# A change to a kernel

A Trainium2 kernel in raw Bass. Each change is traced through the code before it is run; then its result is given, and at the end why.

## The inputs

From the reference program:

~~~python
kernel_name = 'mk_vit_tower_d1_tok_img768_r4_e5d518'
~~~

The reference program's inputs, by name, type and shape:

~~~text
x: float32 [16, 2, 128, 128]
L0_tok_proj_w: float32 [192, 512]
L0_tok_proj_b: float32 [192]
L0_tok_pos_emb: float32 [1, 64, 192]
L0_attn_in_proj_w: float32 [768, 192]
L0_attn_conv_w: float32 [384, 1, 4]
L0_attn_conv_b: float32 [384]
L0_attn_x_proj_w: float32 [80, 384]
L0_attn_dt_proj_w: float32 [384, 48]
L0_attn_dt_proj_b: float32 [384]
L0_attn_A_log: float32 [384, 16]
L0_attn_D: float32 [384]
L0_attn_out_proj_w: float32 [192, 384]
L0_attn_alpha: float32 [384]
L0_attn_feature_gating: float32 [384]
L0_ffn_gate_w: float32 [8, 192]
L0_ffn_w1: float32 [8, 512, 192]
L0_ffn_w2: float32 [8, 192, 512]
L0_ffn_w3: float32 [8, 512, 192]
L0_ffn_ws1: float32 [512, 192]
L0_ffn_ws2: float32 [192, 512]
L0_ffn_ws3: float32 [512, 192]
~~~

## The kernel

This version passes the check below. Parts that the changes do not touch are left out, as marked.

~~~python
import numpy as np
import concourse.bass as bass
import concourse.mybir as mybir
from concourse.alu_op_type import AluOpType as ALU
from contextlib import ExitStack
F32 = mybir.dt.float32
F32R = mybir.dt.float32r
I32 = mybir.dt.int32
U32 = mybir.dt.uint32
ACT = mybir.ActivationFunctionType
AX = mybir.AxisListType
B, C_IN, IMG, PATCH = 16, 2, 128, 16
S = (IMG // PATCH) ** 2
D = 192
DA, DB = 128, D - 128
PD = C_IN * PATCH * PATCH
PK = PD // 128
T = B * S
TT = T // 128
G = 2
GT = T // G
GB = B // G
TPG = TT // G
I = 384
IC = I // 128
N = 16
R = 48
K = 4
NQ = 4
NB = N // NQ
PAIRS = TPG // 2
SLICES = NB * PAIRS
UNIT = 2 * NQ * 128
# ... lines 34 to 39 stand in the diff
SLOT_TILES = (2 * T + E * 127) // 128
TILES = TT + SLOT_TILES
ROW = 2 * DA + 4
FIRST_EXPERT, WEIGHT, TOKEN = 2 * DA, 2 * DA + 1, 2 * DA + 3
EPS = 1e-5
PARAMS = K + 1 + 1 + N + 1 + 1 + 1
P_CW, P_CB, P_DTB, P_A, P_D, P_ALPHA, P_FG = 0, K, K + 1, K + 2, K + 2 + N, K + 3 + N, K + 4 + N
def program(nc, xT_d, projT_d, projb_d, pos_d, inT_d, par_d, xpT_d, dtT_d, outT_d, gateT_d, w13T_d, w2T_d, out_d):
    ctx = ExitStack()
    with ctx:
# ... lines 50 to 55 left out
        STAGE = 3
        front_at = -(-nc.sbuf_base // 32) * 32
        sb("front_memory", [128, 3584])
        at = [front_at]
        def place(name, shape, dt=F32):
            size = -(-4 * int(np.prod(shape[1:])) // 32) * 32
            t = nc.alloc_sbuf_tensor_at(name, shape, dt, offset=at[0])
            at[0] += size
            return t
# ... lines 65 to 67 left out
        xpT = place("xpT", [128, IC, XP])
# ... lines 69 to 72 left out
        at[0] = front_at
        raw = place("raw", [128, STAGE, 2 * HID])
        W13 = 3 * 2 * HID
        LATE = 37376
# ... lines 77 to 93 stand in the diff
        xs_low = place("xs_low", [128, 2, 2, 128], F32R)
        ysb = place("ysb", [128, 2, D])
# ... lines 96 to 103 left out
        par = sb("par", [128, IC, PARAMS])
        negA = sb("negA", [128, IC, N])
        diagD = sb("diagD", [128, IC, 128])
        outT = sb("outT", [128, IC, D])
        gateTa = sb("gateTa", [DA, E])
        gateTb = sb("gateTb", [DB, E])
        ident = sb("ident", [128, 128])
        ones = sb("ones", [128, 128])
        before = sb("before", [128, 128])
# ... lines 113 to 116 left out
        h0 = sb("h0", [128, TT, D])
        xn = sb("xn", [128, TT, ROW])
        stats = sb("stats", [128, TT, 6])
        mv = sb("mv", [128, TT, 2])
        veps = sb("veps", [128, TT])
        rstd = sb("rstd", [128, TT])
        xnT = sb("xnT", [128, 2, T])
        ssm_at = -(-nc.sbuf_base // 32) * 32
        ssm = sb("ssm", [XP, G, GT])
        at[0] = ssm_at
        lg = place("lg", [128, TT, E])
# ... lines 128 to 146 left out
        sg = sb("sg", [128, G, IC, GT])
# ... lines 148 to 150 left out
        at[0] = sg_at
# ... lines 152 to 154 left out
        assert at[0] <= sg_at + 4 * G * IC * GT
# ... lines 156 to 162 stand in the diff
        ld_pos = sem("ld_pos")
# ... lines 164 to 169 left out
        low_ok = sem("low_ok")
        ident_ok = sem("ident_ok")
# ... lines 172 to 177 left out
        aggr_ok = sem("aggr_ok")
# ... lines 179 to 181 left out
        xn_tr = sem("xn_tr")
        xnT_ok = sem("xnT_ok")
        in_mm = sem("in_mm")
        pads_ok = sem("pads_ok")
        hidden_ok = sem("hidden_ok")
        conv_ok = sem("conv_ok")
        h_ok = sem("h_ok")
# ... lines 189 to 193 left out
        bt_ok = sem("bt_ok")
        diag_pool = sem("diag_pool")
        diag_act = sem("diag_act")
        uT_mm = sem("uT_mm")
        uT_ok = sem("uT_ok")
        dt_mm = sem("dt_mm")
        dt_lin = sem("dt_lin")
        lnp_ok = sem("lnp_ok")
        expA_ok = sem("expA_ok")
        negA_ok = sem("negA_ok")
        diag_ok = sem("diag_ok")
        dt_ok = sem("dt_ok")
        u_ok = sem("u_ok")
        starts_ok = sem("starts_ok")
        decay_ok = sem("decay_ok")
        dbu_mm = sem("dbu_mm")
        scan_ok = sem("scan_ok")
        cs_ok = sem("cs_ok")
        nsum_mm = sem("nsum_mm")
        yT_ok = sem("yT_ok")
        ysum_mm = sem("ysum_mm")
        yevac = sem("yevac")
        y_ok = sem("y_ok")
        op_mm = sem("op_mm")
        h1_ok = sem("h1_ok")
        zero_ok = sem("zero_ok")
        zero_st = sem("zero_st")
# ... lines 221 to 244 left out
        token_ok = sem("token_ok")
# ... lines 246 to 252 stand in the diff
        def of_unit(n):
            return n // (IC * SLICES), n // SLICES % IC, n % SLICES
        def unit_banks(n):
            return ps[:, 2 * (n % 2):2 * (n % 2) + 2, :]
# ... lines 257 to 269 stand in the diff
            act.wait_ge(raw_ld[v % STAGE], raw_count(v))
            act.activation(w13[:, e, 2 * half, :], raw[:, v % STAGE, :], ACT.Copy).then_inc(high_ok, 1)
        def raw_count(v):
            return 16 * sum(1 + HALVES[x][1] for x in range(v % STAGE, v + 1, STAGE))
        def low_part(eng, v):
            e, half = HALVES[v]
            eng.wait_ge(high_ok, v + 1)
            wait(eng, low_ok, v)
            rows = slice(DB * half, 128)
            eng.tensor_tensor(w13[rows, e, 1 + half, :], raw[rows, v % STAGE, :],
                              w13[rows, e, 2 * half, :].bitcast(F32), ALU.subtract).then_inc(low_ok, 1)
# ... lines 281 to 301 left out
        def _(sp):
# ... lines 303 to 306 left out
            def load_half(v):
                e, half = HALVES[v]
                wait(sp, low_ok, v - STAGE + 1)
                if half == 0:
                    sp.dma_start(raw[:, v % STAGE, :], w13T_d[e, 0:DA, :]).then_inc(raw_ld[v % STAGE], 16)
                else:
                    for rows in (slice(0, DB), slice(DB, 128)):
                        sp.dma_start(raw[rows, v % STAGE, :], w13T_d[e, DA:D, :]).then_inc(raw_ld[v % STAGE], 16)
# ... lines 315 to 332 left out
            sp.wait_ge(c_st[1], 16 * NB)
            for z in range(NB):
                load_c(1, z)
            sp.wait_ge(dt_mm, IC * G)
# ... lines 337 to 347 stand in the diff
                sp.dma_start(xs[:, r, :], rows_v[n][:, 0:2 * DA]).then_inc(xs_ld[r], 16)
# ... lines 349 to 366 stand in the diff
            load_rows(4, 0)
            with sp.Fori(0, (SLOT_TILES - 5) // 2) as j:
                for n in range(5, 7):
                    load_rows(j * 2 + n, n % 2)
            sp.wait_ge(sum_st, 16 * SLOT_TILES)
        def inverse_deviation(pool, chain, n):
            pool.wait_ge(aggr_ok, n + 1)
            sl = slice(TPG * (n % G), TPG * (n % G) + TPG)
            chain(pool.tensor_scalar(veps[:, sl], mv[:, sl, 1], EPS, 1.0, ALU.add, ALU.mult))
            pool.tensor_tensor(rstd[:, sl], veps[:, sl], neghalf[:, :], ALU.pow).then_inc(rstd_ok, 1)
# ... lines 377 to 384 left out
        def _(pool):
            link = [0]
            def chain(ins):
                link[0] += 1
                ins.then_inc(pool_c, 1)
                pool.wait_ge(pool_c, link[0])
# ... lines 391 to 400 left out
            pool.tensor_copy(xn[:, :, TOKEN], token_i[:, 0:TT]).then_inc(ids_ok, 1)
            chain(pool.memset(zeros[:, :, :], 0.0))
            pool.tensor_copy(zeros[:, :, TOKEN], token_i[:, TT:TT + 1].to_broadcast([128, 4])).then_inc(zero_ok, 1)
            pool.wait_ge(ident_ok, 2)
# ... lines 405 to 411 stand in the diff
                        diagB[:, s, q, :, :], ident[:, :].unsqueeze(1).to_broadcast([128, NQ, 128]),
                        bT[:, 0, 2 * a + q, NQ * z:NQ * (z + 1)].unsqueeze(2).to_broadcast([128, NQ, 128]), ALU.mult)
# ... lines 414 to 429 stand in the diff
            for t in range(TT):
                for k in range(2):
                    pool.indirect_dma_start(
                        out=rows_d, out_offset=bass.IndirectOffsetOnAxis(ap=pos_i[:, k, t:t + 1], axis=0),
                        in_=xn[:, t, :], in_offset=None).then_inc(scat_st, 16)
# ... lines 435 to 449 left out
                    add_result(bass.ds(j * 2 + n, 1), j * 2 + (n + TT), n % 2)
# ... lines 451 to 459 stand in the diff
        def _(act):
            link = [0]
            def chain(ins):
                link[0] += 1
                ins.then_inc(act_c, 1)
                act.wait_ge(act_c, link[0])
# ... lines 466 to 476 left out
            act.dma_start(gateTb[:, :], gateT_d[DA:D, :]).then_inc(ld_mid, 16)
            act.wait_ge(zero_ok, 1)
            for z in range(0, SLOT_TILES, 4):
                end = min(z + 4, SLOT_TILES)
                act.dma_start(rows_v[z:end].rearrange("s p d -> p s d"), zeros[:, 0:end - z, :]).then_inc(zero_st, 16)
# ... lines 482 to 488 stand in the diff
                if m < IC:
                    act.activation(hp[:, g, m, :, K - 1:],
                                   ps[:, PROJ_BANK[n], :].rearrange("p (b s) -> p b s", b=GB),
                                   ACT.Copy).then_inc(hidden_ok, 1)
                else:
                    act.activation(sg[:, g, m - IC, :], ps[:, PROJ_BANK[n], :],
                                   ACT.Copy if g else ACT.Silu).then_inc(hidden_ok, 1)
            def dt_linear(g, i):
                act.wait_ge(dt_mm, IC * g + i + 1)
                x = ps[:, FBANK if g else 1 + i, :]
                act.activation(dt[:, g, i, :], x, ACT.Identity, bias=par[:, i, P_DTB:P_DTB + 1])
# ... lines 500 to 511 stand in the diff
                z, a = s // PAIRS, s % PAIRS
                for q in range(2):
                    for n in range(NQ):
                        c = NQ * z + n
                        last = act.activation(diagB[:, s, q, n, :], ident[:, :], ACT.Copy,
                                              scale=bT[:, g, 2 * a + q, c:c + 1])
                last.then_inc(diag_act, 1)
            def decays_of(k):
                g, i, z = k // (IC * NB), k // NB % IC, k % NB
                act.wait_ge(dt_ok, IC * g + i + 1)
                if k >= DBUF:
                    act.wait_ge(scan_ok, PAIRS * (k - DBUF + 1))
                for n in range(NQ):
                    c = NQ * z + n
                    last = act.activation(
                        decays[:, k % DBUF, :, :, n, :].rearrange("p a q (b s) -> p (a q) b s", b=2)[:, :, :, 1:],
                        dt[:, g, i, :].rearrange("p (a b s) -> p a b s", a=TPG, b=2)[:, :, :, 1:], ACT.Exp,
                        scale=negA[:, i, c:c + 1])
                last.then_inc(decay_ok, 1)
            def y_transposed(z):
                act.wait_ge(nsum_mm, SLICES * (z + 1))
                if z >= 2:
                    act.wait_ge(ysum_mm, z - 1)
                act.activation(yT(z), summed_banks(z), ACT.Copy).then_inc(yT_ok, 1)
# ... lines 536 to 542 left out
            for i in range(IC):
                conv_silu(i)
                projected(IC + i)
# ... lines 546 to 570 stand in the diff
                    dt_linear(1, k - 6)
                if k == 8:
                    dt_softplus(1)
                if k == 11:
                    act.wait_ge(bt_ok, 2)
                if 11 <= k < 15:
# ... lines 577 to 599 stand in the diff
                    source = xnT[:, :, 128 * s:128 * (s + 1)]
# ... lines 601 to 603 left out
                act.activation(xs_high[:, r, :, :], source, ACT.Copy).then_inc(x_high_ok, 1)
            def silu(s, r):
                act.wait_ge(up_a, s + 1)
                wait(act, hm_ok, s - 1)
                act.activation(sa[:, r, :], ps[:, r, :], ACT.Silu).then_inc(sa_ok, 1)
            def h_copy(s, r):
                act.wait_ge(hm_tr, s + 1)
# ... lines 611 to 623 stand in the diff
        @block.vector
        def _(dve):
            link = [0]
            def chain(ins):
# ... lines 628 to 647 stand in the diff
                    dve.tensor_scalar(xn[:, t, 0:D], h0[:, t, :], mv[:, t, 0:1], rstd[:, t:t + 1],
                                      ALU.subtract, ALU.mult).then_inc(xn_ok, 1)
                if n >= G:
                    dve.wait_ge(xn_ok, TPG * (n + 1))
                    tiles = slice(TPG * (n % G), TPG * (n % G) + TPG)
                    dve.tensor_copy(xn[:, tiles, D:2 * DA], xn[:, tiles, DA:D]).then_inc(ends_ok, 1)
# ... lines 654 to 659 stand in the diff
            summed_rows(0, embedded, h0_ok)
            summed_rows(1, embedded, h0_ok, (0, 0))
# ... lines 662 to 669 left out
            def scan_coefficients(g):
                dve.wait_ge(xp_mm, g + 1)
                dve.tensor_copy(ssm[:, g, :], ps[0:XP, FBANK if g else 0, :]).then_inc(ssm_ok, 1)
            def b_columns(g):
                dve.wait_ge(bt_mm, g + 1)
                dve.tensor_copy(bT[:, g, :, :], ps[:, FBANK if g else 0, 0:TPG * N].rearrange("p (a n) -> p a n", a=TPG)
# ... lines 676 to 682 stand in the diff
                    ins = dve.scalar_tensor_tensor(out, hp[:, g, i, :, k:k + S], par[:, i, P_CW + k:P_CW + k + 1],
                                                   out, ALU.mult, ALU.add)
                    if k == K - 1:
# ... lines 686 to 716 stand in the diff
                if n >= SLOTS:
                    dve.wait_ge(nsum_mm, n - SLOTS + 1)
                dve.tensor_tensor_scan(
                    states[:, n % SLOTS, :], decays[:, n // PAIRS % DBUF, n % PAIRS, :, :, :].rearrange("p q n s -> p (q n s)"),
                    unit_banks(n).rearrange("p b n -> p (b n)"), 0.0, ALU.mult, ALU.add).then_inc(scan_ok, 1)
            def gated_sum(z):
                g, i = z // IC, z % IC
                dve.wait_ge(ysum_mm, z + 1)
                dve.wait_ge(hidden_ok, 4 * IC + 1 if g else 3 * IC)
                dve.tensor_tensor(sg[:, g, i, :], ps[:, YBANK, :], sg[:, g, i, :], ALU.mult).then_inc(yevac, 1)
# ... lines 727 to 757 stand in the diff
                dve.wait_ge(lexp_ok, 1)
                chain(dve.tensor_reduce(red[:, 1, :], sc[:, :, :], AX.X, ALU.add))
# ... lines 760 to 767 left out
            def one_hots():
# ... lines 769 to 780 left out
            def token_weights():
# ... lines 782 to 789 left out
            def tile_counts():
# ... lines 791 to 815 left out
            def slot_weights():
# ... lines 817 to 841 left out
            def result(s, r):
# ... lines 843 to 849 left out
                n = slice(s - TT, s - TT + 1) if isinstance(s, int) else bass.ds(s + -TT, 1)
# ... lines 851 to 859 stand in the diff
        @block.tensor
# ... lines 861 to 876 stand in the diff
            for t in range(TT):
                if t <= TPG:
# ... lines 879 to 889 left out
            def project(n):
                g, m = ORDER[n]
                if n in PROJ_FREE:
                    pe.wait_ge(hidden_ok, PROJ_FREE[n])
                pe.matmul(ps[:, PROJ_BANK[n], :], inTa[:, 128 * m:128 * (m + 1)], xnT[:, 0, GT * g:GT * (g + 1)],
                          start=True, stop=False)
                pe.matmul(ps[:, PROJ_BANK[n], :], inTb[:, 128 * m:128 * (m + 1)], xnT[0:DB, 1, GT * g:GT * (g + 1)],
# ... lines 897 to 906 stand in the diff
                pe.wait_ge(ssm_ok, g + 1)
                rows = slice(ROW_B, ROW_B + N)
                for q in range(TPG):
                    last = pe.transpose(ps[:, FBANK if g else 0, N * q:N * (q + 1)], ssm[rows, g, 128 * q:128 * (q + 1)],
                                        ident[rows, rows])
# ... lines 912 to 918 stand in the diff
                    pe.wait_ge(ssm_ok, 1)
                pe.matmul(ps[:, FBANK if g else 1 + i, :], dtT[:, 128 * i:128 * (i + 1)], ssm[0:R, g, :],
                          start=True, stop=True).then_inc(dt_mm, 1)
            def u_transposes(g, i):
# ... lines 923 to 932 stand in the diff
            pe.wait_ge(ld_par, 48)
# ... lines 934 to 941 left out
            coefficients(0)
# ... lines 943 to 952 stand in the diff
                    pe.wait_ge(bt_ok, 1)
# ... lines 954 to 956 left out
                if s == 0:
# ... lines 958 to 968 stand in the diff
                                     diagB[:, s, q, :, :].rearrange("p n t -> p (n t)"), start=True, stop=True)
                last.then_inc(dbu_mm, 1)
            def summed(n):
                z, s = n // SLICES, n % SLICES
                pe.wait_ge(cs_ok, n + 1)
                if s == 0:
# ... lines 975 to 981 stand in the diff
# ... lines 982 to 987 left out
            def skip_and_sum(z):
                g, i = z // IC, z % IC
                if z:
# ... lines 991 to 1015 stand in the diff
                    if n == 26:
                        pe.wait_ge(uT_ok, IC * G)
# ... lines 1018 to 1041 stand in the diff
            def x_transposes(s, r):
# ... lines 1043 to 1072 left out
                last.then_inc(hm_tr, 1)
# ... lines 1074 to 1094 stand in the diff
                    pe.matmul(o, ones[:, :], mcum[:, :, :].rearrange("p e t -> p (e t)"), start=True, stop=True)
# ... lines 1096 to 1140 left out
~~~

## The check

Each version is built for the chip and then run in the instruction-level simulator with its race detector on. The run must end, and the outputs must be finite and agree with the reference within bounds. A version can fail by a data race, a semaphore race, a deadlock, NaN or inf, wrong values, a read of memory that it has not written, or a refusal by the build. The simulator fills memory that was never written with NaN and refuses most reads of bytes that still belong to an earlier tile.

## Change 1, to the kernel above

~~~diff
--- before.py
+++ after.py
@@ -34,6 +34,7 @@
 UNITS = G * IC * SLICES
 ROW_B, ROW_C, XP = 64, 96, 112
 SLOTS, DBUF = 4, 3
+POOL_SLICES = 5
 E = 8
 HID = 512
 HC = HID // 128
@@ -77,17 +78,20 @@
         late_at = -(-nc.sbuf_base // 32) * 32
         sb("late_memory", [128, LATE])
         at[0] = late_at
-        dt = place("dt", [128, G, IC, GT])
-        uT = place("uT", [128, G, IC, GT])
+        steps_and_inputs = place("dt_uT", [128, G, 2, IC, GT])
+        dt, uT = (steps_and_inputs[:, :, n, :, :] for n in range(2))
         diagB = place("diagB", [128, SLICES, 2, NQ, 128])
         decays = place("decays", [128, DBUF, 2, 2, NQ, 128])
-        h = place("h", [128, G, IC, GT])
         states = place("states", [128, SLOTS, UNIT])
+        u = place("u", [128, IC, GT])
+        hid1 = place("hidden1", [128, IC, GT])
+        w13_end = at[0]
+        hid = [place("hidden0", [128, IC, GT]), hid1]
         c_all = place("c_all", [128, SLICES, UNIT])
-        u = place("u", [128, IC, GT])
         assert at[0] <= late_at + 4 * LATE
         at[0] = late_at
         w13 = place("w13", [128, E + 1, 3, 2 * HID], F32R)
+        assert at[0] == w13_end
         w2 = place("w2", [128, E + 1, HC * D])
         xs = place("xs", [128, 2, 2 * DA])
         xs_high = place("xs_high", [128, 2, 2, 128], F32R)
@@ -156,7 +160,7 @@
         xT = c_all[:, :, :].rearrange("p s n -> p (s n)")[:, 0:PK * T].rearrange("p (k t) -> p k t", k=PK)
         hp = states[:, :, :].rearrange("p r n -> p (r n)")[:, 0:G * IC * GB * (S + K - 1)].rearrange(
             "p (g i b s) -> p g i b s", g=G, i=IC, b=GB)
-        zeros = uT[:, :, :, :].rearrange("p g i n -> p (g i n)")[:, 0:4 * ROW].rearrange("p (s d) -> p s d", s=4)
+        zeros = uT[:, 1, :, :].rearrange("p i n -> p (i n)")[:, 0:4 * ROW].rearrange("p (s d) -> p s d", s=4)
         ps = ctx.enter_context(nc.psum_tensor("ps", [128, 8, 512], F32))
         ld_x = [sem(f"ld_x{n}") for n in range(TPG + 1)]
         ld_proj = sem("ld_proj")
@@ -246,7 +250,8 @@
         add_start = sem("add_start")
         spare_st = sem("spare_st")
         sum_st = sem("sum_st")
-        OBANK = (0, 7)
+        def with_output_bank(t):
+            return ps[:, YBANK if t > TPG and t % 2 else FBANK, 0:D]
         ORDER = [(0, 0), (0, 1), (0, 2), (1, 0), (1, 1), (1, 2), (0, 3), (0, 4), (0, 5), (1, 3), (1, 4), (1, 5)]
         PROJ_BANK = [4, 5, 6, 7, 4, 5, 5, 6, 7, 7, 7, 7]
         YBANK, FBANK = 6, 7
@@ -257,13 +262,13 @@
         def summed_banks(z):
             return ps[:, 4 + z % 2, :]
         def yT(z):
-            return xnT[:, z % 2, 0:GT]
+            return xnT[:, z % 2, GT * (z // IC):GT * (z // IC + 1)]
         rows_v = rows_d.rearrange("(s p) d -> s p d", p=128)
         sum_v = out_d.rearrange("(s p) d -> s p d", p=128)
         HALVES = [(e, half) for e in range(E + 1) for half in range(2)]
-        IN_DT, BEFORE_DOWN, BEFORE_SCATTER = 2, 6, 8
+        IN_DT, BEFORE_SCATTER = 2, 10
         def late_halves(s):
-            first = BEFORE_SCATTER + 2 * (s - 2)
+            first = BEFORE_SCATTER + 2 * (s - 3)
             return range(max(first, BEFORE_SCATTER), min(first + 2, len(HALVES)))
         def high_part(act, v):
             e, half = HALVES[v]
@@ -337,11 +342,18 @@
             sp.wait_ge(in_mm, 4 * IC)
             for v in range(STAGE):
                 load_half(v)
-            sp.wait_ge(cs_ok, UNITS)
-            for e in range(E + 1):
+            def load_w2(e):
                 sp.dma_start(w2[:, e, :].rearrange("p (c d) -> p c d", c=HC),
                              w2T_d[e].rearrange("(c p) d -> p c d", p=128)).then_inc(ld_w2 if e else ld_w2s, 16)
-            for v in range(STAGE, BEFORE_SCATTER + STAGE):
+            sp.wait_ge(ysum_mm, IC)
+            for e in range(2):
+                load_w2(e)
+            for v in range(STAGE, IN_DT + STAGE):
+                load_half(v)
+            sp.wait_ge(cs_ok, UNITS)
+            for e in range(2, E + 1):
+                load_w2(e)
+            for v in range(IN_DT + STAGE, IN_DT + STAGE + 3):
                 load_half(v)
             def load_rows(n, r):
                 wait(sp, xs_tr, n - 1)
@@ -349,18 +361,16 @@
             def store_shared(n):
                 sp.wait_ge(ysb_ok, n + 1)
                 sp.dma_start(sum_v[n], ysb[:, n % 2, :]).then_inc(y_st[n % 2], 16)
-            EARLY = TT // 2 + 1
+            EARLY = TT - 1
             for n in range(EARLY):
-                for v in late_halves(n + 1):
-                    if v + STAGE < len(HALVES):
-                        load_half(v + STAGE)
+                first = IN_DT + STAGE + 3 + 2 * n
+                for v in range(first, min(first + 2, len(HALVES))):
+                    load_half(v)
                 store_shared(n)
             sp.wait_ge(scat_st, 16 * 2 * TT)
             for n in range(2):
                 load_rows(n, n)
             sp.dma_start(info[:, :, :], rows_v[:, :, 2 * DA:].rearrange("s p d -> p s d")).then_inc(info_ld, 16)
-            for n in range(EARLY, TT - 1):
-                store_shared(n)
             for n in range(2, 4):
                 load_rows(n, n % 2)
             store_shared(TT - 1)
@@ -405,7 +415,7 @@
             for g in range(G):
                 inverse_deviation(pool, chain, g)
             pool.wait_ge(bt_ok, 1)
-            for s in range(SLICES // 2):
+            for s in range(POOL_SLICES):
                 z, a = s // PAIRS, s % PAIRS
                 for q in range(2):
                     ins = pool.tensor_tensor(
@@ -414,16 +424,22 @@
                 ins.then_inc(diag_pool, 1)
             for n in range(UNITS):
                 weighted(pool, n)
-                if n == 17:
-                    for i in range(IC):
-                        pool.wait_ge(dt_ok, IC + i + 1)
-                        pool.tensor_tensor(u[:, i, :], dt[:, 1, i, :], h[:, 1, i, :], ALU.mult).then_inc(u_ok, 1)
-            for v in range(BEFORE_DOWN):
+                if n in (17, 18, 19):
+                    i = n - 17
+                    pool.wait_ge(dt_ok, IC + i + 1)
+                    pool.tensor_tensor(u[:, i, :], dt[:, 1, i, :], hid[1][:, i, :], ALU.mult).then_inc(u_ok, 1)
+                if n in (36, 38):
+                    pool.wait_ge(cs_ok, n + 1)
+                    low_part(pool, (n - 36) // 2)
+                    pool.wait_ge(low_ok, (n - 34) // 2)
+                if n == 42:
+                    inverse_deviation(pool, chain, G)
+            pool.wait_ge(cs_ok, UNITS)
+            for v in range(IN_DT, IN_DT + 2):
                 low_part(pool, v)
-            pool.wait_ge(low_ok, BEFORE_DOWN)
-            for g in range(G):
-                inverse_deviation(pool, chain, G + g)
-            for v in range(BEFORE_DOWN, BEFORE_SCATTER):
+            pool.wait_ge(low_ok, IN_DT + 2)
+            inverse_deviation(pool, chain, G + 1)
+            for v in range(IN_DT + 2, BEFORE_SCATTER):
                 low_part(pool, v)
             pool.wait_ge(low_ok, BEFORE_SCATTER)
             pool.wait_ge(pos_ok, 1)
@@ -451,9 +467,9 @@
         def transposed_to_sbuf(act, n):
             g = n % G
             act.wait_ge(xn_tr, n + 1)
-            bank, end = (2, DB) if n < G else (4, 128)
-            act.activation(xnT[:, 0, g * GT:(g + 1) * GT], ps[:, bank, :], ACT.Copy).then_inc(xnT_ok, 1)
-            act.activation(xnT[0:end, 1, g * GT:(g + 1) * GT], ps[0:end, bank + 1, :], ACT.Copy).then_inc(xnT_ok, 1)
+            banks, end = ((2, 3), DB) if n < G else ((FBANK, 4), 128)
+            act.activation(xnT[:, 0, g * GT:(g + 1) * GT], ps[:, banks[0], :], ACT.Copy).then_inc(xnT_ok, 1)
+            act.activation(xnT[0:end, 1, g * GT:(g + 1) * GT], ps[0:end, banks[1], :], ACT.Copy).then_inc(xnT_ok, 1)
             if n >= G:
                 act.wait_ge(xnT_ok, 2 * (n + 1))
         @block.scalar
@@ -482,7 +498,7 @@
             act.dma_start(sum_v[TT], zeros[:, 0, 0:D]).then_inc(spare_st, 16)
             def conv_silu(i):
                 act.wait_ge(conv_ok, i + 1)
-                act.activation(h[:, 0, i, :], h[:, 0, i, :], ACT.Silu).then_inc(h_ok, 1)
+                act.activation(hid[0][:, i, :], hid[0][:, i, :], ACT.Silu).then_inc(h_ok, 1)
             def projected(n):
                 g, m = ORDER[n]
                 act.wait_ge(in_mm, n + 1)
@@ -500,12 +516,13 @@
                 act.activation(u[:, i, :], x, ACT.Abs, bias=par[:, i, P_DTB:P_DTB + 1]).then_inc(dt_lin, 1)
             def dt_softplus(g):
                 act.wait_ge(dt_lin, IC * (g + 1))
+                act.preload_act_table_set("natural_log_exp_and_others")
                 chain(act.activation(u[:, :, :], u[:, :, :], ACT.Exp, scale=-1.0))
                 for i in range(IC):
                     act.activation(u[:, i, :], u[:, i, :], ACT.Ln, bias=1.0).then_inc(lnp_ok, 1)
             def u_transposed(g, i):
                 act.wait_ge(uT_mm, IC * g + i + 1)
-                act.activation(uT[:, g, i, :], ps[:, FBANK if g else 4, :], ACT.Copy).then_inc(uT_ok, 1)
+                act.activation(uT[:, g, i, :], ps[:, FBANK if g or i else 4, :], ACT.Copy).then_inc(uT_ok, 1)
             def diagonals(g, s):
                 if g:
                     act.wait_ge(dbu_mm, 2 * SLICES + s + 1)
@@ -546,25 +563,26 @@
             for i in range(IC):
                 dt_linear(0, i)
             dt_softplus(0)
-            act.wait_ge(zero_st, 16 * -(-SLOT_TILES // 4))
-            act.wait_ge(spare_st, 16)
+            act.wait_ge(bt_ok, 1)
+            diagonals(0, 5)
             act.wait_ge(negA_ok, 1)
             act.wait_ge(starts_ok, 1)
             u_transposed(0, 0)
             decays_of(0)
-            act.wait_ge(bt_ok, 1)
-            for k in range(1, G * IC * NB):
+            decays_of(1)
+            diagonals(0, 6)
+            decays_of(2)
+            diagonals(0, 7)
+            decays_of(3)
+            act.wait_ge(conv_ok, IC * G)
+            act.activation(hid[1][:, :, :], hid[1][:, :, :], ACT.Silu).then_inc(h_ok, IC)
+            for n in range(2 * IC, 3 * IC):
+                projected(n)
+            u_transposed(0, 1)
+            for k in range(4, G * IC * NB):
                 decays_of(k)
-                if k == 1:
-                    u_transposed(0, 1)
+                if k == 5:
                     u_transposed(0, 2)
-                if k == 2:
-                    for s in range(SLICES // 2, SLICES):
-                        diagonals(0, s)
-                    act.wait_ge(conv_ok, IC * G)
-                    act.activation(h[:, 1, :, :], h[:, 1, :, :], ACT.Silu).then_inc(h_ok, IC)
-                    for n in range(2 * IC, 3 * IC):
-                        projected(n)
                 if 6 <= k < 6 + IC:
                     if k == 6:
                         act.wait_ge(uT_mm, IC)
@@ -577,23 +595,23 @@
                     for s in range(PAIRS * (k - 11), PAIRS * (k - 10)):
                         diagonals(1, s)
                 if k == 12:
+                    act.wait_ge(zero_st, 16 * -(-SLOT_TILES // 4))
+                    act.wait_ge(spare_st, 16)
                     for i in range(IC):
                         u_transposed(1, i)
                 if 15 <= k < 15 + IC:
                     projected(3 * IC + k - 15)
+                if k == 17:
+                    act.wait_ge(dbu_mm, IC * SLICES)
+                    for v in range(IN_DT):
+                        high_part(act, v)
                 if k == 18:
                     act.wait_ge(hidden_ok, 4 * IC)
                     act.activation(sg[:, 1, :, :], sg[:, 1, :, :], ACT.Silu).then_inc(hidden_ok, 1)
                 if k % NB == NB - 1 and k >= 2 * NB - 1:
                     y_transposed(k // NB - 1)
-            act.wait_ge(decay_ok, G * IC * NB)
-            for v in range(IN_DT):
-                high_part(act, v)
-            act.wait_ge(dbu_mm, UNITS)
-            y_transposed(G * IC - 1)
-            for v in range(IN_DT, BEFORE_DOWN):
-                high_part(act, v)
             transposed_to_sbuf(act, G)
+            act.wait_ge(cs_ok, UNITS - 1)
             def x_high(s, r):
                 wait(act, up_c, s - 1)
                 if isinstance(s, int) and s < TT:
@@ -611,13 +629,21 @@
                 act.activation(hT[:, r, :, :], ps[:, 5, :].rearrange("p (c n) -> p c n", c=HC),
                                ACT.Copy).then_inc(hT_ok, 1)
             def between(s):
-                if s == -1:
-                    for v in range(BEFORE_DOWN, BEFORE_SCATTER):
+                if s == 0:
+                    act.wait_ge(dbu_mm, UNITS)
+                    y_transposed(G * IC - 1)
+                    act.wait_ge(ysum_mm, G * IC)
+                    for v in range(IN_DT, IN_DT + 2):
                         high_part(act, v)
+                if s == 1:
                     transposed_to_sbuf(act, G + 1)
-                if s == 0:
+                    for v in range(IN_DT + 2, IN_DT + 5):
+                        high_part(act, v)
+                if s == 2:
                     act.wait_ge(lmax_ok, 1)
                     act.activation(sc[:, :, :], lg[:, :, :], ACT.Exp).then_inc(lexp_ok, 1)
+                    for v in range(IN_DT + 5, BEFORE_SCATTER):
+                        high_part(act, v)
                 for v in late_halves(s):
                     high_part(act, v)
             stage_loop(act, [(1, silu), (2, x_high), (0, h_copy)], between)
@@ -628,20 +654,25 @@
                 link[0] += 1
                 ins.then_inc(dve_c, 1)
                 dve.wait_ge(dve_c, link[0])
+            def statistics(t, added):
+                dve.wait_ge(added, t + 1)
+                dve.bn_stats(stats[:, t, :], h0[:, t, :])
+            def moments(g, added):
+                tiles = range(TPG * g, TPG * (g + 1))
+                dve.wait_ge(added, TPG * (g + 1))
+                chain(dve.bn_stats(stats[:, tiles[-1], :], h0[:, tiles[-1], :]))
+                for t in tiles:
+                    last = dve.bn_aggr(mv[:, t, :], stats[:, t, :])
+                last.then_inc(aggr_ok, 1)
             def summed_rows(g, add, added, last_norm=None):
                 tiles = range(TPG * g, TPG * (g + 1))
                 for t in tiles:
                     add(t)
                     if t > tiles[0]:
-                        dve.wait_ge(added, t)
-                        dve.bn_stats(stats[:, t - 1, :], h0[:, t - 1, :])
+                        statistics(t - 1, added)
                     if last_norm and t == tiles[last_norm[1]]:
                         normed(last_norm[0])
-                dve.wait_ge(added, TPG * (g + 1))
-                chain(dve.bn_stats(stats[:, t, :], h0[:, t, :]))
-                for t in tiles:
-                    last = dve.bn_aggr(mv[:, t, :], stats[:, t, :])
-                last.then_inc(aggr_ok, 1)
+                moments(g, added)
             def normed(n):
                 dve.wait_ge(rstd_ok, n + 1)
                 for t in range(TPG * (n % G), TPG * (n % G) + TPG):
@@ -654,6 +685,7 @@
             dve.memset(hp[:, :, :, :, 0:K - 1].rearrange("p g i b s -> p (g i b) s"), 0.0).then_inc(pads_ok, 1)
             dve.wait_ge(ld_pos, 48)
             chain(dve.tensor_tensor(posb[:, :], posb[:, :], projb[:, :], ALU.add))
+            dve.memset(decays[:, :, :, :, :, 0::S].rearrange("p r a q n b -> p (r a q n) b"), 0.0).then_inc(starts_ok, 1)
             def embedded(t):
                 dve.wait_ge(patch_mm, t + 1)
                 dve.tensor_tensor(h0[:, t, :], ps[:, t % 2, 0:D], posb[:, :], ALU.add).then_inc(h0_ok, 1)
@@ -676,7 +708,7 @@
                                 ).then_inc(bt_ok, 1)
             def convolved(g, i):
                 dve.wait_ge(hidden_ok, IC * g + i + 1)
-                out = h[:, g, i, :].rearrange("p (b s) -> p b s", b=GB)
+                out = hid[g][:, i, :].rearrange("p (b s) -> p b s", b=GB)
                 chain(dve.tensor_scalar(out, hp[:, g, i, :, 0:S], par[:, i, P_CW:P_CW + 1],
                                         par[:, i, P_CB:P_CB + 1], ALU.mult, ALU.add))
                 for k in range(1, K):
@@ -686,31 +718,27 @@
                         ins.then_inc(conv_ok, 1)
                     else:
                         chain(ins)
+            dve.wait_ge(ident_ok, 2)
+            for i in range(IC):
+                dve.tensor_scalar(diagD[:, i, :], ident[:, :], par[:, i, P_D:P_D + 1], None,
+                                  ALU.mult).then_inc(diag_ok, 1)
+            dve.wait_ge(expA_ok, 1)
+            dve.tensor_scalar(negA[:, :, :], negA[:, :, :], -1.0, None, ALU.mult).then_inc(negA_ok, 1)
             for i in range(IC):
                 convolved(0, i)
             convolved(1, 0)
             scan_coefficients(0)
             b_columns(0)
-            for i in range(1, IC):
-                convolved(1, i)
-            dve.wait_ge(ident_ok, 2)
-            dve.wait_ge(conv_ok, IC * G)
-            dve.memset(decays[:, :, :, :, :, 0::S].rearrange("p r a q n b -> p (r a q n) b"), 0.0).then_inc(starts_ok, 1)
-            for i in range(IC):
-                dve.tensor_scalar(diagD[:, i, :], ident[:, :], par[:, i, P_D:P_D + 1], None,
-                                  ALU.mult).then_inc(diag_ok, 1)
-            dve.wait_ge(expA_ok, 1)
-            dve.tensor_scalar(negA[:, :, :], negA[:, :, :], -1.0, None, ALU.mult).then_inc(negA_ok, 1)
-            def time_steps(g):
-                for i in range(IC):
-                    dve.wait_ge(lnp_ok, IC * g + i + 1)
-                    chain(dve.scalar_tensor_tensor(dt[:, g, i, :], dt[:, g, i, :], 0.0, u[:, i, :],
-                                                   ALU.max, ALU.add))
-                    end = dt[:, g, i, S - 1::S]
-                    dve.tensor_scalar(end, end, par[:, i, P_ALPHA:P_ALPHA + 1], None, ALU.mult).then_inc(dt_ok, 1)
-                    if g == 0:
-                        dve.wait_ge(dt_ok, i + 1)
-                        dve.tensor_tensor(u[:, i, :], dt[:, 0, i, :], h[:, 0, i, :], ALU.mult).then_inc(u_ok, 1)
+            convolved(1, 1)
+            def time_step(g, i):
+                dve.wait_ge(lnp_ok, IC * g + i + 1)
+                chain(dve.scalar_tensor_tensor(dt[:, g, i, :], dt[:, g, i, :], 0.0, u[:, i, :],
+                                               ALU.max, ALU.add))
+                end = dt[:, g, i, S - 1::S]
+                dve.tensor_scalar(end, end, par[:, i, P_ALPHA:P_ALPHA + 1], None, ALU.mult).then_inc(dt_ok, 1)
+                if g == 0:
+                    dve.wait_ge(dt_ok, i + 1)
+                    dve.tensor_tensor(u[:, i, :], dt[:, 0, i, :], hid[0][:, i, :], ALU.mult).then_inc(u_ok, 1)
             def scanned(n):
                 dve.wait_ge(decay_ok, n // PAIRS + 1)
                 dve.wait_ge(dbu_mm, n + 1)
@@ -727,31 +755,41 @@
                 dve.wait_ge(yevac, z + 1)
                 end = sg[:, g, i, S - 1::S]
                 dve.tensor_scalar(end, end, par[:, i, P_FG:P_FG + 1], None, ALU.mult).then_inc(y_ok, 1)
-            time_steps(0)
+            def with_output(t):
+                dve.wait_ge(op_mm, t + 1)
+                dve.tensor_tensor(h0[:, t, :], with_output_bank(t), h0[:, t, :], ALU.add).then_inc(h1_ok, 1)
+            time_step(0, 0)
             for n in range(UNITS):
                 scanned(n)
-                if n == 6:
+                if n == 1:
+                    convolved(1, 2)
+                    dve.wait_ge(conv_ok, IC * G)
+                if n in (3, 5):
+                    time_step(0, (n - 1) // 2)
+                if n == 7:
                     scan_coefficients(1)
                 if n == 8:
                     b_columns(1)
-                if n == 16:
-                    time_steps(1)
+                if n in (16, 17, 18):
+                    time_step(1, n - 16)
                 if n % SLICES == SLICES - 2 and n >= SLICES:
                     gated_sum(n // SLICES - 1)
-            gated_sum(G * IC - 1)
-            dve.wait_ge(xn_tr, G)
-            def with_output(t):
-                dve.wait_ge(op_mm, t + 1)
-                dve.tensor_tensor(h0[:, t, :], ps[:, OBANK[t % 2], 0:D], h0[:, t, :], ALU.add).then_inc(h1_ok, 1)
-            summed_rows(0, with_output, h1_ok)
-            summed_rows(1, with_output, h1_ok, (G, 1))
+                if n in (34, 36, 38, 40):
+                    with_output((n - 34) // 2)
+                if n in (35, 37, 39):
+                    statistics((n - 35) // 2, h1_ok)
+                if n == 41:
+                    moments(0, h1_ok)
+                if n == 45:
+                    normed(G)
             def over_e(ap):
                 return ap.unsqueeze(2).to_broadcast([128, TT, E])
             def second_rows():
-                normed(G + 1)
+                gated_sum(G * IC - 1)
+                summed_rows(1, with_output, h1_ok)
             def shifted_logits():
                 dve.wait_ge(lg_mm, G)
-                chain(dve.tensor_copy(lg[:, :, :], ps[:, 7, 0:TT * E].rearrange("p (t e) -> p t e", t=TT)))
+                chain(dve.tensor_copy(lg[:, :, :], ps[:, 4, 0:TT * E].rearrange("p (t e) -> p t e", t=TT)))
                 chain(dve.tensor_reduce(red[:, 0, :], lg[:, :, :], AX.X, ALU.max))
                 dve.tensor_tensor(lg[:, :, :], lg[:, :, :], over_e(red[:, 0, :]), ALU.subtract).then_inc(lmax_ok, 1)
             def top_two():
@@ -851,9 +889,11 @@
                 dve.tensor_tensor(ysb[:, r, :], ps[:, 6 + r, 0:D], weight[:, n].to_broadcast([128, D]),
                                   ALU.mult).then_inc(ysb_ok, 1)
             def between(s):
-                for stage in {-1: (second_rows,), 0: (shifted_logits, top_two), 1: (one_hots, token_weights),
-                              2: (tile_counts, slots), 3: (tile_experts,), TT + 1: (slot_weights,)}.get(s, ()):
+                for stage in {0: (second_rows,), 2: (shifted_logits, top_two), 3: (one_hots, token_weights),
+                              4: (tile_counts, slots), 5: (tile_experts,), TT + 1: (slot_weights,)}.get(s, ()):
                     stage()
+                if s == 1:
+                    normed(G + 1)
                 for v in late_halves(s):
                     low_part(dve, v)
             stage_loop(dve, [(1, gated), (2, x_low), (-1, result)], between)
@@ -861,16 +901,19 @@
         def _(pe):
             def transposes(n):
                 g = n % G
-                if n:
-                    pe.wait_ge(xnT_ok, 2 * n)
-                bank, end = (2, DB) if n < G else (4, 128)
+                if n < G:
+                    banks, end = (2, 3), DB
+                else:
+                    banks, end = (FBANK, 4), 128
+                if n == 1:
+                    pe.wait_ge(xnT_ok, 2)
                 for q in range(TPG):
                     pe.wait_ge(xn_ok, TPG * n + q + 1)
-                    pe.transpose(ps[:, bank, 128 * q:128 * (q + 1)], xn[:, TPG * g + q, 0:DA], ident[:, :])
+                    pe.transpose(ps[:, banks[0], 128 * q:128 * (q + 1)], xn[:, TPG * g + q, 0:DA], ident[:, :])
                 if n >= G:
                     pe.wait_ge(ends_ok, n - G + 1)
                 for q in range(TPG):
-                    last = pe.transpose(ps[0:end, bank + 1, 128 * q:128 * (q + 1)], xn[:, TPG * g + q, DA:DA + end],
+                    last = pe.transpose(ps[0:end, banks[1], 128 * q:128 * (q + 1)], xn[:, TPG * g + q, DA:DA + end],
                                         ident[:, :])
                 last.then_inc(xn_tr, 1)
             pe.wait_ge(ld_proj, 16)
@@ -897,10 +940,10 @@
                           start=False, stop=True).then_inc(in_mm, 1)
             def coefficients(g):
                 if g:
-                    pe.wait_ge(hidden_ok, 3 * IC)
+                    pe.wait_ge(uT_ok, 2)
                 for i in range(IC):
                     pe.wait_ge(h_ok, IC * g + i + 1)
-                    last = pe.matmul(ps[0:XP, FBANK if g else 0, :], xpT[:, i, :], h[:, g, i, :],
+                    last = pe.matmul(ps[0:XP, FBANK if g else 0, :], xpT[:, i, :], hid[g][:, i, :],
                                      start=(i == 0), stop=(i == IC - 1))
                 last.then_inc(xp_mm, 1)
             def b_transposes(g):
@@ -912,7 +955,7 @@
                 last.then_inc(bt_mm, 1)
             def time_step_product(g, i):
                 if g:
-                    pe.wait_ge(bt_ok, 2)
+                    pe.wait_ge(uT_ok, IC)
                     if i:
                         pe.wait_ge(dt_lin, IC * g + i)
                 else:
@@ -923,10 +966,14 @@
                 pe.wait_ge(u_ok, IC * g + i + 1)
                 if g:
                     pe.wait_ge(dt_lin, IC * G)
+                elif i == 1:
+                    pe.wait_ge(hidden_ok, 3 * IC)
+                elif i == 2:
+                    pe.wait_ge(bt_ok, 2)
                 if i:
                     pe.wait_ge(uT_ok, IC * g + i)
                 for q in range(TPG):
-                    last = pe.transpose(ps[:, FBANK if g else 4, 128 * q:128 * (q + 1)], u[:, i, 128 * q:128 * (q + 1)],
+                    last = pe.transpose(ps[:, FBANK if g or i else 4, 128 * q:128 * (q + 1)], u[:, i, 128 * q:128 * (q + 1)],
                                         ident[:, :])
                 last.then_inc(uT_mm, 1)
             pe.wait_ge(xnT_ok, 2)
@@ -943,10 +990,11 @@
             for i in range(IC):
                 time_step_product(0, i)
             b_transposes(0)
-            for n in range(2 * IC, 3 * IC):
+            for n in range(2 * IC, 3 * IC - 1):
                 project(n)
             pe.wait_ge(diag_ok, IC)
             u_transposes(0, 0)
+            project(3 * IC - 1)
             def inputs(n):
                 g, i, s = of_unit(n)
                 if n == 0:
@@ -958,11 +1006,11 @@
                     pe.wait_ge(uT_ok, IC * g + i + 1)
                 if i == 0:
                     if g:
-                        pe.wait_ge(diag_act, SLICES // 2 + s + 1)
-                    elif s < SLICES // 2:
+                        pe.wait_ge(diag_act, SLICES - POOL_SLICES + s + 1)
+                    elif s < POOL_SLICES:
                         pe.wait_ge(diag_pool, s + 1)
                     else:
-                        pe.wait_ge(diag_act, s - SLICES // 2 + 1)
+                        pe.wait_ge(diag_act, s - POOL_SLICES + 1)
                 for q in range(2):
                     t = 2 * (s % PAIRS) + q
                     last = pe.matmul(unit_banks(n)[:, q, :], uT[:, g, i, 128 * t:128 * (t + 1)],
@@ -975,7 +1023,7 @@
                     if z >= 2:
                         pe.wait_ge(yT_ok, z - 1)
                     else:
-                        pe.wait_ge(uT_ok, IC) if z == 0 else pe.wait_ge(hidden_ok, 2 * IC + 1)
+                        pe.wait_ge(uT_ok, 1) if z == 0 else pe.wait_ge(hidden_ok, 2 * IC + 1)
                 for q in range(2):
                     t = 2 * (s % PAIRS) + q
                     for c in range(NQ):
@@ -991,25 +1039,38 @@
                     pe.wait_ge(yevac, z)
                 else:
                     pe.wait_ge(hidden_ok, 2 * IC + 2)
-                pe.matmul(ps[:, YBANK, :], diagD[:, i, :], h[:, g, i, :], start=True, stop=True)
+                pe.matmul(ps[:, YBANK, :], diagD[:, i, :], hid[g][:, i, :], start=True, stop=True)
                 pe.wait_ge(yT_ok, z + 1)
                 for q in range(TPG):
                     last = pe.matmul(ps[:, YBANK, 128 * q:128 * (q + 1)], yT(z)[:, 128 * q:128 * (q + 1)], ident[:, :],
                                      start=False, stop=True, is_transpose=True, skip_group_check=True)
                 last.then_inc(ysum_mm, 1)
+            def output(t):
+                g, q = t // TPG, t % TPG
+                if q == 0:
+                    pe.wait_ge(y_ok, IC * (g + 1))
+                    pe.wait_ge(xnT_ok, 2 * (G + 1)) if g else pe.wait_ge(hidden_ok, 4 * IC)
+                if g == 0 and t or g and q >= 2:
+                    pe.wait_ge(h1_ok, t - g)
+                for i in range(IC):
+                    last = pe.matmul(with_output_bank(t), sg[:, g, i, 128 * q:128 * (q + 1)], outT[:, i, :],
+                                     start=(i == 0), stop=(i == IC - 1))
+                last.then_inc(op_mm, 1)
             LAG = SLOTS - 1
             for n in range(UNITS):
                 inputs(n)
-                if n in (1, 2):
-                    u_transposes(0, n)
+                if n in (34, 36, 38, 40):
+                    output((n - 34) // 2)
                 if n >= LAG:
                     summed(n - LAG)
-                if n == 6:
+                if n in (6, 10):
+                    u_transposes(0, (n - 2) // 4)
+                if n == 7:
                     coefficients(1)
-                if n == 8:
+                if n == 9:
                     b_transposes(1)
-                if n in (9, 11, 13):
-                    time_step_product(1, (n - 9) // 2)
+                if n in (10, 12, 14):
+                    time_step_product(1, (n - 10) // 2)
                 if n in (20, 21, 22):
                     u_transposes(1, n - 20)
                 if n in (26, 28, 30):
@@ -1018,24 +1079,13 @@
                     project(3 * IC + (n - 26) // 2)
                 if n >= SLICES + LAG and n % SLICES == LAG + 1:
                     skip_and_sum(n // SLICES - 1)
-            for n in range(UNITS - LAG, UNITS):
+            transposes(G)
+            for n in range(UNITS - LAG, UNITS - 1):
                 summed(n)
-            skip_and_sum(G * IC - 1)
-            for t in range(TT):
-                g, q = t // TPG, t % TPG
-                if q == 0:
-                    pe.wait_ge(y_ok, IC * (g + 1))
-                if t >= 2:
-                    pe.wait_ge(h1_ok, t - 1)
-                for i in range(IC):
-                    last = pe.matmul(ps[:, OBANK[t % 2], 0:D], sg[:, g, i, 128 * q:128 * (q + 1)], outT[:, i, :],
-                                     start=(i == 0), stop=(i == IC - 1))
-                last.then_inc(op_mm, 1)
-            pe.wait_ge(h1_ok, TT)
             def logits(g):
                 pe.wait_ge(xnT_ok, 2 * (G + g + 1))
                 for t in range(TPG * g, TPG * (g + 1)):
-                    o = ps[:, 7, t * E:(t + 1) * E]
+                    o = ps[:, 4, t * E:(t + 1) * E]
                     pe.matmul(o, xnT[:, 0, 128 * t:128 * (t + 1)], gateTa[:, :], start=True, stop=False)
                     last = pe.matmul(o, xnT[0:DB, 1, 128 * t:128 * (t + 1)], gateTb[:, :], start=False, stop=True)
                 last.then_inc(lg_mm, 1)
@@ -1074,21 +1124,30 @@
             def down(s, r):
                 we = expert(w2, s)
                 pe.wait_ge(hT_ok, s + 1)
+                if isinstance(s, int) and s == 0:
+                    pe.wait_ge(h1_ok, TT)
+                if isinstance(s, int) and s == 1:
+                    pe.wait_ge(xnT_ok, 2 * (G + 2))
                 wait(pe, ysb_ok, s - 1)
                 for c in range(HC):
                     last = pe.matmul(ps[:, 6 + r, 0:D], hT[:, r, c, :], we[:, c * D:(c + 1) * D],
                                      start=(c == 0), stop=(c == HC - 1))
                 last.then_inc(down_mm, 1)
             def between(s):
-                if s == -2:
-                    transposes(G)
-                    logits(0)
-                    transposes(G + 1)
+                if s == -1:
                     pe.wait_ge(ld_w2s, 16)
                     pe.wait_ge(low_ok, 2)
                 if s == 0:
+                    summed(UNITS - 1)
+                    skip_and_sum(G * IC - 1)
+                    for t in range(TPG, TT):
+                        output(t)
+                if s == 1:
+                    transposes(G + 1)
+                if s == 2:
+                    logits(0)
                     logits(1)
-                if s == 2:
+                if s == 4:
                     pe.wait_ge(mcum_ok, 1)
                     pe.wait_ge(consts_ok, 3)
                     o = ps[:, 4, 0:E * (TT + 1)]
~~~

### Trace

1. Diff, in order.
- POOL_SLICES = 5.
- The late region is relaid: dt/uT interleaved per group, h split into hid[0] and hid[1], w13_end asserted.
- zeros moves to uT group 1.
- OBANK becomes with_output_bank (banks 7 and 6); yT uses both halves of xnT; BEFORE_SCATTER = 10 and late_halves shifts by one step.
- SP: w2 loads split, raw halves loaded earlier, EARLY = TT - 1, later store loop removed.
- Pool: five diagonals, u products at 17..19, low parts at 36/38, rstd at 42.
- ACT: reordered diagonals, decays, high parts; final transposes in banks 7 and 4.
- DVE: memset, diagD and negA moved up; convolved(1,2), time steps and output sums inside the scan loop.
- PE: output products and u_transposes inside the loop; the tail moves into between(0), between(1), between(2).

2. Sizes in floats. dt_uT 6144, diagB 8192, decays 6144, states 4096, u 1536, hidden1 1536: total 27648. w13 is 9*3*1024 = 27648, so the new assert holds. hidden0 ends at 29184 and c_all at 37376 = LATE. Space closes exactly.

3. Does w13 expert 0 (0..3072) hit live data at k == 17? It covers dt[0] and uT[0]. `act.wait_ge(dbu_mm, IC * SLICES)` is 24, so every group 0 read of uT is done; decays_of(14) already waited scan_ok 24, past k=11. Expert 1 (dt[1], uT[1]) is written in between(0) after dbu_mm 48 and ysum_mm 6. w2 experts 0 and 1 are 27648..29184, exactly hid[0], loaded after ysum_mm 3, when skip_and_sum(0..2) are complete. Safe.

4. Does a scan destroy hp before convolved(1,2)? hp(1,2) lies at 5*536 = 2680..3216 of states. scanned(0) and scanned(1) write 0..2047. convolved(1,2) follows n == 1, with a conv_ok 6 wait, before scanned(2) writes 2048..3071. hp(1,1) at 2144..2680 is also finished. Closed by offsets.

5. zeros: 4*260 = 1040 floats inside uT[1] (1536). u_transposed(1, i) at k == 12 comes after the zero_st and spare_st waits. Closed.

6. First scan trips. ACT does diagonals(0,5), u_transposed(0,0), decays 0,1, diagonal 6, decays 2, diagonal 7, decays 3 (scan_ok 2). PE inputs(5), (6), (7) want diag_act 1, 2, 3. PE n=6 u_transposes(0,1) wants u_ok 2 (DVE after scanned(3)) and hidden_ok 9 (ACT after decays_of(3)). PE n=10 u_transposes(0,2) wants bt_ok 2; DVE gives it after scanned(8), bt_mm 2 coming from PE n=9. time_step_product(1,0) wants uT_ok 3, which ACT gives after decays_of(5), needing scan_ok 6. All progress.

7. Middle trips: ACT k=12 waits uT_mm 6 from PE n=22; inputs(22) needs about scan_ok 21, and scanned(20) needs decay_ok 11, already given. y_transposed(3) writes xnT half 1 after nsum_mm 32, past project(11) at n=30. No cycle and no overlap.

8. Banks. output(0) in bank 7 waits hidden_ok 12. transposes(G) writes banks 7 and 4: xn_ok 9 follows h1_ok 4, and skip_and_sum(4) at n=44 waited yT_ok 5, so bank 4 is evacuated. output(4) waits xnT_ok 6; outputs 6 and 7 wait h1_ok 5 and 6; output(5) in bank 6 rests on y_ok 6. The Trainium skill warns that accesses by two engines to one bank and quadrant collide; these waits separate them.

9. Raw halves. load 3, 4 want low_ok 1, 2 (Pool at 36, 38); 5, 6, 7 want 3, 4, 5. SP trip n loads 8+2n, 9+2n: n=1 wants low_ok 8, 9; n=2 wants 10, 11, given by DVE in between(3); n=4 loads 16, 17, wanting 14, 15, given by between(5). The halves end at n=4 and fit late_halves(3..6).

10. Now `EARLY = TT - 1` = 7. Before `load_rows(0, 0)`, SP must pass store_shared(0..6), the last being `sp.wait_ge(ysb_ok, 7)`. Can DVE give ysb_ok 7 without routed rows? Its stages are `[(1, gated), (2, x_low), (-1, result)]`, so step s handles x_low(s+2) and result(s-1). result(6), the seventh ysb_ok, is at step 7. x_low(8) is at step 6, ahead of it.

11. Does x_low(8) need a loaded row? Tile 8 is the first with s >= TT. x_high takes xnT only `if isinstance(s, int) and s < TT`; otherwise its source comes from the transposes of xs, filled by load_rows(0). x_low subtracts that tile's high part, so it needs x_high(8) first. Its body and stage_loop are left out, but the offsets are printed.

12. The cycle: SP at store_shared(6) waits ysb_ok 7; DVE result(6) stands behind x_low(8); x_low(8) waits ACT x_high(8); that waits PE transposes of xs[0]; these wait xs_ld, whose DMA SP has not issued. The Trainium skill's advice on hangs names exactly such an unsatisfiable set of semaphore waits.

13. Could the old bound show that the offsets are misread? EARLY was TT // 2 + 1 = 5: the last early store, tile 4, needs result(4) at step 5, one step ahead of x_low(8). The removed loop stored tiles 5 and 6 after rows 0 and 1 were on their way; result(6) at step 7 then precedes the need for row 2 at step 8. The old order matches a continuous pipeline, and the new one crosses it by two tiles. Only a stage_loop that drains between shared and routed tiles would avoid this, and nothing printed indicates a drain.

14. Weighing: layout, banks and the scan loop close. The store-before-load order on SP closes a wait cycle on every schedule. The forecast is a hang around the first routed tile; the residual doubt is the unprinted stage_loop.

Verdict before the run: it deadlocks (chance of passing: 23 in 100).

### Result

The version failed with a data race.

~~~text
PsumBankConflict: PSUM bank conflict (core 0): PE WRITE(ps) and the earlier Activation READ(ps) both use PSUM bank 4, partitions 0-31, and nothing orders them: the earlier instruction is Activation instruction #271 and engine PE is only synchronized with Activation instructions through #269.
Prior Instruction I-942 : ACT Activation out=[dt.float32@xnT_set+1536:[[2048, 128], [1, 512]]] in=[dt.float32@ps_set+2048:[[4096, 128], [1, 512]], 0, 1, 0] func=ActivationFunctionType.Copy  update:S[xnT_ok]++1
Current Instruction I-2780 :  PE Matmult wait:S[xnT_ok]>=6 out=[dt.float32@ps_set+2048:[[4096, 128], [1, 8]]] in=[dt.float32@gateTa_set:[[8, 128], [1, 8]], dt.float32@xnT_set:[[2048, 128], [1, 128]]] start_tensor_calc=True stop_tensor_calc=False tile_size=(128, 128) tile_position=(0, 0) 
~~~

## Trying a fix

The message names a PE Matmult writing eight columns of bank 4 under `xnT_ok` 6, and Activation #271, which reads that bank into `xnT+1536`. Offset 1536 is half 1, group 1: the second copy of `transposed_to_sbuf(act, G + 1)`, which brings `xnT_ok` to 8. The Matmult is `logits(0)`. The change moved logits from bank 7 to bank 4 and runs `transposes(G + 1)` before them, so 6 covers only the older group's copies; `logits(1)`'s 8 comes too late. Both calls need 8. Waiting inside `logits` keeps the new bank and order. Behind this lies step 12's wait cycle, likely because `stage_loop` is left out: five early stores end at `result(4)`, before `x_low(8)`; seven do not. That bound and its later stores must return.

~~~diff
--- before.py
+++ after.py
@@ -362,5 +362,5 @@
                 sp.wait_ge(ysb_ok, n + 1)
                 sp.dma_start(sum_v[n], ysb[:, n % 2, :]).then_inc(y_st[n % 2], 16)
-            EARLY = TT - 1
+            EARLY = TT // 2 + 1
             for n in range(EARLY):
                 first = IN_DT + STAGE + 3 + 2 * n
@@ -372,4 +372,6 @@
                 load_rows(n, n)
             sp.dma_start(info[:, :, :], rows_v[:, :, 2 * DA:].rearrange("s p d -> p s d")).then_inc(info_ld, 16)
+            for n in range(EARLY, TT - 1):
+                store_shared(n)
             for n in range(2, 4):
                 load_rows(n, n % 2)
@@ -1084,5 +1086,5 @@
                 summed(n)
             def logits(g):
-                pe.wait_ge(xnT_ok, 2 * (G + g + 1))
+                pe.wait_ge(xnT_ok, 2 * (G + G))
                 for t in range(TPG * g, TPG * (g + 1)):
                     o = ps[:, 4, t * E:(t + 1) * E]
~~~

With count 8 both reads of bank 4 precede the first logits write. The wait adds no cycle, since `logits(1)` already needed 8 and `transposes(G + 1)` stands earlier on PE. Five early trips still load all eighteen halves, the last two at n = 4, and stores 5 and 6 follow the first two row loads. The remaining risk is another fault in the later routed tiles, which the stopped run may not have reached. Chance of passing: 77 in 100.

The patched version passed the check.

The run confirms that the patched version passes, though not on a chip. Waiting for 8 cures the reported race without excess order. The store hunk gives up issuing stores 5 and 6 before the `scat_st` wait. It rests on a guess at the left-out `stage_loop`, and no run tested it alone. "Five early trips still load all eighteen halves" is false: they load 8 to 17, and eight halves are loaded before them.

## Why change 1 failed

Before the change, the logits used bank 7 and the final transposes banks 4 and 5, and `pe.wait_ge(h1_ok, TT)` had already closed DVE's reads of bank 7, so a count that covered the operands was enough for `logits(0)`.

The rule is in the message and in the Trainium skill's PSUM page: two engines on one bank and quadrant must be ordered. A run on a chip can go wrong if the two accesses overlap: the page reports a collision error and wrong reads, and the matmul can also overwrite columns 0 to 7 before ACT copies them.

The trace in hindsight. Step 8 went wrong. It checked the transposes and outputs, then wrote "these waits separate them" without visiting `logits`, whose bank the diff changes. Step 1 mentioned the moved tail but not that bank.

Step 14 repeated the error by stating that the banks close, and it ranked a hang first. Even if the cycle of steps 10 to 12 exists, it lies around `x_low(8)`, at step 6 of the stage loop, whereas the unordered write stands in `between(2)`. No run showed the hang: the race was reported first, and the patched version no longer has the suspect store order. The printed offsets support the suspicion, but its proof needs the left-out `stage_loop`, so "on every schedule" was stronger than the evidence. Step 9 also misplaces two counts, without bearing on the race: `low_ok` 10 comes from Pool's `low_part` of half 9, and 14 from `between(4)`.

To carry over. When a change moves a PSUM result to another bank, or reorders accesses to a bank, check that the waits order it against every other engine's access to that bank and quadrant, not only after the arrival of the operands.
